# Sharing image 0's float32 tap loads between the sync and GpSimd DMA queues

A Trainium2 kernel in raw Bass, reviewed for correctness before it was run.

## The reference

~~~python
import numpy as np
import jax
import jax.numpy as jnp
def _softmax(x, axis=-1):
    return jax.nn.softmax(x, axis=axis)
def _gelu(x):
    return jax.nn.gelu(x, approximate=True)
def _silu(x):
    return jax.nn.silu(x)
def _sigmoid(x):
    return jax.nn.sigmoid(x)
def _layernorm(x, axis=-1, eps=1e-05):
    m = jnp.mean(x, axis=axis, keepdims=True)
    v = jnp.var(x, axis=axis, keepdims=True)
    return (x - m) / jnp.sqrt(v + eps)
def _scatter_add(tgt, idx, src, axis=0):
    return tgt.at[idx].add(src)
def _segment_sum(src, seg, n):
    return jax.ops.segment_sum(src, seg, n)
kernel_name = 'mk_conv_seq_d2_conv_nhwc64_r4_99efa2'
def setup_inputs(seed: int=0):
    np.random.seed(seed)
    _w = jnp.asarray
    def _rec_inputs():
        import jax
        import jax.numpy as jnp
        _gk = jax.random.key(seed)
        x = -0.0003929 + 0.9999 * jax.random.normal(jax.random.fold_in(_gk, 1), (4, 64, 64, 16), jnp.float32)
        return x
    x = _rec_inputs()
    def _L0_conv_setup():
        import jax, jax.numpy as jnp
        import numpy as np
        from jax import lax
        DIM = 16
        HID = 32
        EPS = 0.001
        def _ln(x, g, b):
            mu = jnp.mean(x, axis=-1, keepdims=True)
            var = jnp.mean(jnp.square(x - mu), axis=-1, keepdims=True)
            return (x - mu) * lax.rsqrt(var + EPS) * g + b
        def _pw(x, w, b):
            return jnp.einsum('bhwc,cd->bhwd', x, w) + b
        key = jax.random.key(seed)
        ks = jax.random.split(key, 12)
        s = lambda fi, fo: (2.0 / (fi + fo)) ** 0.5
        inp = {'x': jax.random.normal(ks[0], (4, 64, 64, DIM), dtype=jnp.float32), 'g1': jnp.ones((DIM,), jnp.float32), 'b1': jnp.zeros((DIM,), jnp.float32), 'g2': jnp.ones((DIM,), jnp.float32), 'b2': jnp.zeros((DIM,), jnp.float32), 'w_te': jax.random.normal(ks[1], (DIM, HID), jnp.float32) * s(DIM, HID), 'b_te': jnp.zeros((HID,), jnp.float32), 'w_fc': jax.random.normal(ks[2], (2 * HID, 2 * HID), jnp.float32) * s(2 * HID, 2 * HID), 'b_fc': jnp.zeros((2 * HID,), jnp.float32), 'w_tp': jax.random.normal(ks[3], (HID, DIM), jnp.float32) * s(HID, DIM), 'b_tp': jnp.zeros((DIM,), jnp.float32), 'w_fe': jax.random.normal(ks[4], (DIM, HID), jnp.float32) * s(DIM, HID), 'b_fe': jnp.zeros((HID,), jnp.float32), 'w_dw': jax.random.normal(ks[5], (3, 3, 1, HID), jnp.float32) * 0.1, 'b_dw': jnp.zeros((HID,), jnp.float32), 'w_fp': jax.random.normal(ks[6], (HID, DIM), jnp.float32) * s(HID, DIM), 'b_fp': jnp.zeros((DIM,), jnp.float32)}
        return inp
    _L0_conv_all = _L0_conv_setup()
    _L0_conv_in = {k: v for k, v in _L0_conv_all.items() if k in ('g1', 'b1', 'g2', 'b2', 'w_te', 'b_te', 'w_fc', 'b_fc', 'w_tp', 'b_tp', 'w_fe', 'b_fe', 'w_dw', 'b_dw', 'w_fp', 'b_fp')}
    del _L0_conv_all
    def _L1_conv_setup():
        import jax, jax.numpy as jnp
        import numpy as np
        from jax import lax
        HEADS = 2
        PATCH = 8
        DIM = 16
        HID = DIM * 6 * HEADS
        EPS = 1e-06
        def layernorm(x, scale, bias):
            m = jnp.mean(x, axis=-1, keepdims=True)
            v = jnp.var(x, axis=-1, keepdims=True)
            return (x - m) * lax.rsqrt(v + EPS) * scale + bias
        def x_to_patch(x, heads, p):
            n, H, W, C = x.shape
            c, h, w = (C // heads, H // p, W // p)
            x = x.reshape(n, h, p, w, p, c, heads)
            return x.transpose(0, 6, 5, 1, 3, 2, 4)
        def patch_to_x(xp):
            n, heads, c, h, w, p1, p2 = xp.shape
            x = xp.transpose(0, 3, 5, 4, 6, 2, 1)
            return x.reshape(n, h * p1, w * p2, c * heads)
        key = jax.random.key(seed)
        ks = jax.random.split(key, 8)
        x = jax.random.normal(ks[0], (1, 48, 48, DIM), jnp.float32)
        w_hidden = jax.random.normal(ks[1], (DIM, HID), jnp.float32) / np.sqrt(DIM)
        w_qkv = jax.random.normal(ks[2], (3, 3, HID, HID), jnp.float32) / np.sqrt(9 * HID)
        w_out = jax.random.normal(ks[3], (2 * DIM * HEADS, DIM), jnp.float32) / np.sqrt(2 * DIM * HEADS)
        ln1_scale = 1.0 + 0.02 * jax.random.normal(ks[4], (DIM,), jnp.float32)
        ln1_bias = 0.02 * jax.random.normal(ks[5], (DIM,), jnp.float32)
        ln2_scale = 1.0 + 0.02 * jax.random.normal(ks[6], (2 * DIM * HEADS,), jnp.float32)
        ln2_bias = 0.02 * jax.random.normal(ks[7], (2 * DIM * HEADS,), jnp.float32)
        return {'x': x, 'w_hidden': w_hidden, 'w_qkv': w_qkv, 'w_out': w_out, 'ln1_scale': ln1_scale, 'ln1_bias': ln1_bias, 'ln2_scale': ln2_scale, 'ln2_bias': ln2_bias}
    _L1_conv_all = _L1_conv_setup()
    _L1_conv_in = {k: v for k, v in _L1_conv_all.items() if k in ('w_hidden', 'w_qkv', 'w_out', 'ln1_scale', 'ln1_bias', 'ln2_scale', 'ln2_bias')}
    del _L1_conv_all
    return {'x': x, 'L0_conv_g1': _L0_conv_in['g1'], 'L0_conv_b1': _L0_conv_in['b1'], 'L0_conv_g2': _L0_conv_in['g2'], 'L0_conv_b2': _L0_conv_in['b2'], 'L0_conv_w_te': _L0_conv_in['w_te'], 'L0_conv_b_te': _L0_conv_in['b_te'], 'L0_conv_w_fc': _L0_conv_in['w_fc'], 'L0_conv_b_fc': _L0_conv_in['b_fc'], 'L0_conv_w_tp': _L0_conv_in['w_tp'], 'L0_conv_b_tp': _L0_conv_in['b_tp'], 'L0_conv_w_fe': _L0_conv_in['w_fe'], 'L0_conv_b_fe': _L0_conv_in['b_fe'], 'L0_conv_w_dw': _L0_conv_in['w_dw'], 'L0_conv_b_dw': _L0_conv_in['b_dw'], 'L0_conv_w_fp': _L0_conv_in['w_fp'], 'L0_conv_b_fp': _L0_conv_in['b_fp'], 'L1_conv_w_hidden': _L1_conv_in['w_hidden'], 'L1_conv_w_qkv': _L1_conv_in['w_qkv'], 'L1_conv_w_out': _L1_conv_in['w_out'], 'L1_conv_ln1_scale': _L1_conv_in['ln1_scale'], 'L1_conv_ln1_bias': _L1_conv_in['ln1_bias'], 'L1_conv_ln2_scale': _L1_conv_in['ln2_scale'], 'L1_conv_ln2_bias': _L1_conv_in['ln2_bias']}
def reference(x, L0_conv_g1, L0_conv_b1, L0_conv_g2, L0_conv_b2, L0_conv_w_te, L0_conv_b_te, L0_conv_w_fc, L0_conv_b_fc, L0_conv_w_tp, L0_conv_b_tp, L0_conv_w_fe, L0_conv_b_fe, L0_conv_w_dw, L0_conv_b_dw, L0_conv_w_fp, L0_conv_b_fp, L1_conv_w_hidden, L1_conv_w_qkv, L1_conv_w_out, L1_conv_ln1_scale, L1_conv_ln1_bias, L1_conv_ln2_scale, L1_conv_ln2_bias):
    import jax
    import jax.numpy as jnp
    def _L0_conv_ref(x, g1, b1, g2, b2, w_te, b_te, w_fc, b_fc, w_tp, b_tp, w_fe, b_fe, w_dw, b_dw, w_fp, b_fp):
        import jax, jax.numpy as jnp
        import numpy as np
        from jax import lax
        DIM = 16
        HID = 32
        EPS = 0.001
        def _ln(x, g, b):
            mu = jnp.mean(x, axis=-1, keepdims=True)
            var = jnp.mean(jnp.square(x - mu), axis=-1, keepdims=True)
            return (x - mu) * lax.rsqrt(var + EPS) * g + b
        def _pw(x, w, b):
            return jnp.einsum('bhwc,cd->bhwd', x, w) + b
        h = _pw(_ln(x, g1, b1), w_te, b_te)
        F = jnp.fft.fft2(h.astype(jnp.complex64), axes=(1, 2))
        fr = jnp.concatenate([jnp.real(F), jnp.imag(F)], axis=-1)
        fc = jax.nn.gelu(_pw(fr, w_fc, b_fc), approximate=False)
        re, im = (fc[..., :HID], fc[..., HID:])
        sp = jnp.real(jnp.fft.ifft2(re + 1j * im, axes=(1, 2)))
        x1 = x + _pw(sp, w_tp, b_tp)
        h2 = _pw(_ln(x1, g2, b2), w_fe, b_fe)
        d = lax.conv_general_dilated(h2, w_dw, window_strides=(1, 1), padding='SAME', dimension_numbers=('NHWC', 'HWIO', 'NHWC'), feature_group_count=HID) + b_dw
        d = jax.nn.gelu(d, approximate=False)
        return x1 + _pw(d, w_fp, b_fp)
    def _L1_conv_ref(x, w_hidden, w_qkv, w_out, ln1_scale, ln1_bias, ln2_scale, ln2_bias):
        import jax, jax.numpy as jnp
        import numpy as np
        from jax import lax
        HEADS = 2
        PATCH = 8
        DIM = 16
        HID = DIM * 6 * HEADS
        EPS = 1e-06
        def layernorm(x, scale, bias):
            m = jnp.mean(x, axis=-1, keepdims=True)
            v = jnp.var(x, axis=-1, keepdims=True)
            return (x - m) * lax.rsqrt(v + EPS) * scale + bias
        def x_to_patch(x, heads, p):
            n, H, W, C = x.shape
            c, h, w = (C // heads, H // p, W // p)
            x = x.reshape(n, h, p, w, p, c, heads)
            return x.transpose(0, 6, 5, 1, 3, 2, 4)
        def patch_to_x(xp):
            n, heads, c, h, w, p1, p2 = xp.shape
            x = xp.transpose(0, 3, 5, 4, 6, 2, 1)
            return x.reshape(n, h * p1, w * p2, c * heads)
        xn = layernorm(x, ln1_scale, ln1_bias)
        hidden = jnp.einsum('nhwc,co->nhwo', xn, w_hidden)
        qkv = lax.conv_general_dilated(hidden, w_qkv, window_strides=(1, 1), padding='SAME', dimension_numbers=('NHWC', 'HWIO', 'NHWC'))
        q, k, v = jnp.split(qkv, 3, axis=-1)
        qp = x_to_patch(q, HEADS, PATCH)
        kp = x_to_patch(k, HEADS, PATCH)
        out = jnp.fft.irfft2(jnp.fft.rfft2(qp) * jnp.fft.rfft2(kp), s=(PATCH, PATCH))
        out = patch_to_x(out)
        out = layernorm(out, ln2_scale, ln2_bias)
        out = v * out
        out = jnp.einsum('nhwc,co->nhwo', out, w_out)
        return out + x
    def _gn(v, G=32, eps=1e-05):
        B_, H_, W_, C_ = v.shape
        g = v.reshape(B_, H_, W_, G, C_ // G)
        m = jnp.mean(g, axis=(1, 2, 4), keepdims=True)
        s = jnp.var(g, axis=(1, 2, 4), keepdims=True)
        return ((g - m) / jnp.sqrt(s + eps)).reshape(v.shape)
    def _ln_c(v, eps=1e-06):
        m = jnp.mean(v, axis=-1, keepdims=True)
        s = jnp.var(v, axis=-1, keepdims=True)
        return (v - m) / jnp.sqrt(s + eps)
    def _ln_t(v, eps=1e-05):
        m = jnp.mean(v, axis=-1, keepdims=True)
        s = jnp.var(v, axis=-1, keepdims=True)
        return (v - m) / jnp.sqrt(s + eps)
    def _to_tokens(v):
        B_, H_, W_, C_ = v.shape
        return v.reshape(B_, H_ * W_, C_)
    def _from_tokens(t, like):
        return t.reshape(like.shape)
    x = _L0_conv_ref(x, L0_conv_g1, L0_conv_b1, L0_conv_g2, L0_conv_b2, L0_conv_w_te, L0_conv_b_te, L0_conv_w_fc, L0_conv_b_fc, L0_conv_w_tp, L0_conv_b_tp, L0_conv_w_fe, L0_conv_b_fe, L0_conv_w_dw, L0_conv_b_dw, L0_conv_w_fp, L0_conv_b_fp)
    x = _L1_conv_ref(x, L1_conv_w_hidden, L1_conv_w_qkv, L1_conv_w_out, L1_conv_ln1_scale, L1_conv_ln1_bias, L1_conv_ln2_scale, L1_conv_ln2_bias)
    return x
_drawn_inputs = setup_inputs
def setup_inputs(seed=0):
    import zlib
    import numpy as np
    out = dict(_drawn_inputs(seed))
    spreads = {'L0_conv_g1': (1.0, 0.2),
     'L0_conv_b1': (0.0, 0.1),
     'L0_conv_g2': (1.0, 0.2),
     'L0_conv_b2': (0.0, 0.283),
     'L0_conv_b_te': (0.0, 0.1),
     'L0_conv_b_fc': (0.0, 0.8),
     'L0_conv_b_tp': (0.0, 0.1),
     'L0_conv_b_fe': (0.0, 0.1),
     'L0_conv_b_dw': (0.0, 0.1),
     'L0_conv_b_fp': (0.0, 0.1)}
    factors = {'L1_conv_ln2_scale': 3.846, 'L1_conv_ln2_bias': 4.116}
    for name, (base, spread) in spreads.items():
        noise = np.random.default_rng([zlib.crc32(name.encode()), seed]).standard_normal(out[name].shape)
        drawn = base * np.exp(spread * noise) if base else spread * noise
        out[name] = jnp.asarray(drawn.astype(out[name].dtype))
    for name, factor in factors.items():
        out[name] = (out[name] * factor).astype(out[name].dtype)
    return out
~~~

## The kernel before

This version passed the check below.

Parts that the change does not touch are left out, as marked.

~~~python
from contextlib import ExitStack
import numpy as np
import concourse.bass as bass
from concourse import mybir
F32, BF16 = mybir.dt.float32, mybir.dt.bfloat16
ACT = mybir.ActivationFunctionType
ALU = mybir.AluOpType
AX = mybir.AxisListType
P = 128
NB, S, C = 4, 64, 16
G2 = NB // 2
H0 = 32
U = S // 2 + 1
S2 = S + 2
HID = 192
CH = HID // 3
SL, NC = 32, 30
TAPS = 9
SLOTS = 8 + 2
FULL = P // C
UV = U * S
EPS0, EPS1 = 1e-3, 1e-6
NX = 4
NW = S // NX
WJ = NX + 2
KW = WJ * C + WJ
WARM = 7
FPN = 96
def columns(*sizes):
    at, place = 0, {}
    for name, n in sizes:
        place[name] = (at, at + n)
        at += n
    return place, at
FIRST, NFIRST = columns(("f1c", 2 * U), ("f1s", 2 * U), ("mask", 2 * NB), ("sign", 1))
MORE, NMORE = columns(("dre", S), ("dim", S), ("selre", S), ("selim", S), ("ev", 2 * S), ("e2re", P), ("e2im", P), ("ident", P),
                      ("dq", P), ("inv", P), ("mean", 2 * C))
TAPC, NTAPC = columns(("rep", KW), ("onessel", KW), ("one1", KW))
SPLIT = [(d, w) for w in range(3) for d in range(3) if (d, w) != (2, 2)]
VECS = "b_te b1 g1 b_fc g2 b2 b_dw ln2_scale ln2_bias ln1_scale ln1_bias".split()
WTS, NWTS = columns(("teT", NB * C), ("te", H0), ("fc", 4 * H0), ("fc2", 4 * H0), ("vecs", len(VECS)), ("tp", 2 * C), ("fe", H0),
                    ("bfe", H0), ("dw", 3 * NX * H0), ("wfp", FPN), ("wo", 2 * C), ("b_tp", C), ("b_fp", C), ("hid", 2 * H0))
def constants():
    first, more, taps = np.zeros((P, NFIRST)), np.zeros((P, NMORE)), np.zeros((C, NTAPC))
    def put(name, a):
        for place, k in ((FIRST, first), (MORE, more), (TAPC, taps)):
            if name in place:
                lo, hi = place[name]
                k[:a.shape[0], lo:hi] = a.reshape(a.shape[0], hi - lo)
    n = np.arange(S)
    th = 2 * np.pi * np.outer(n, np.arange(U)) / S
    eye2 = np.eye(2)
    put("f1c", np.einsum("ab,yu->aybu", eye2, np.cos(th)).reshape(P, 2 * U))
    put("f1s", np.einsum("ab,yu->aybu", eye2, -np.sin(th)).reshape(P, 2 * U))
    ph = 2 * np.pi * np.outer(n, n) / S
    co, si = np.cos(ph), np.sin(ph)
    put("dre", np.concatenate([co, si]))
    put("dim", np.concatenate([-si, co]))
    mask = np.zeros((2, NB, C, 2, NB))
    for b in range(NB):
        mask[:, b, :, 0, b] = 1
        mask[0, b, :, 1, b] = 1
        mask[1, b, :, 1, b] = -1
    put("mask", mask.reshape(P, 2 * NB))
    sign = np.ones((P, 1))
    sign[3 * H0:] = -1
    put("sign", sign)
    sel = np.zeros((2, NB, 2, C, NB, C))
    for r in range(2):
        for b in range(NB):
            sel[r, b, r, :, b, :] = np.eye(C)
    put("selre", sel[0].reshape(P, S))
    put("selim", sel[1].reshape(P, S))
    put("ev", np.block([[co, si], [-si, co]]))
    w = np.zeros(S)
    w[:U] = 2
# ... lines 77 to 103 left out
    put("rep", np.concatenate([np.tile(np.eye(C), (1, WJ)), np.zeros((C, WJ))], 1))
    put("onessel", np.concatenate([np.zeros((C, WJ * C)), np.ones((C, WJ))], 1))
    put("one1", np.concatenate([np.zeros((1, WJ * C)), np.ones((1, WJ))], 1))
    ones = np.zeros((WJ, NW, NB, S2))
    for j in range(WJ):
        for t in range(NW):
# ... lines 110 to 112 left out
def laid_out(i):
    w = np.zeros((P, NWTS), np.float32)
    def put(name, a, row=0, at=0):
        lo = WTS[name][0] + at
        w[row:row + a.shape[0], lo:lo + a.shape[1]] = a
    for b in range(NB):
        put("teT", i["L0_conv_w_te"].T, at=C * b)
    put("te", i["L0_conv_w_te"])
    for r in range(2):
        put("fc", i["L0_conv_w_fc"][H0 * r:H0 * r + H0], at=2 * H0 * r)
        put("fc2", i["L0_conv_w_fc"][0:H0], at=2 * H0 * r)
    copies = {"g1": 8, "b_fc": 2, "b_dw": 4, "ln2_scale": 2, "ln2_bias": 2, "ln1_scale": 8, "ln1_bias": 8}
    for n, v in enumerate(VECS):
        a = i[("L1_conv_" if v.startswith("ln") else "L0_conv_") + v]
        put("vecs", np.tile(a, copies.get(v, 1))[:, None], at=n)
    for q in range(4):
# ... lines 129 to 133 left out
    put("bfe", i["L0_conv_b_fe"][None])
    for dy in range(3):
        for xx in range(NX):
            for dx in range(3):
                j = xx + dx
                for row, n in ((j * C, C), (WJ * C + j, 1)):
                    put("dw", np.broadcast_to(i["L0_conv_w_dw"][dy, dx], (n, H0)), row, H0 * (NX * dy + xx))
    put("b_tp", np.broadcast_to(i["L0_conv_b_tp"], (P, C)))
    put("b_fp", np.broadcast_to(i["L0_conv_b_fp"], (P, C)))
    for q in range(2):
        put("hid", i["L1_conv_w_hidden"][:, 96 * q:96 * q + 96].T, at=H0 * q)
    wq = i["L1_conv_w_qkv"].transpose(2, 1, 0, 3).reshape(2, HID // 2, TAPS * HID).transpose(1, 0, 2)
    return w, np.ascontiguousarray(wq)
def two_blocks(nc, x, weights, wqkv, first, more, taps, ones_rows, out):
    with ExitStack() as ctx:
        def sb(name, shape, dtype=F32):
            return ctx.enter_context(nc.sbuf_tensor(name, shape, dtype))
        def sem(name):
            return ctx.enter_context(nc.semaphore(name))
        bank = [ctx.enter_context(nc.psum_tensor(f"bank{i}", [P, 512], F32)) for i in range(8)]
        padded = nc.dram_tensor("padded", (SLOTS, C, NB, 8 * S2), F32, kind="Internal").ap()
        parts = nc.dram_tensor("parts", (NB, 8, 3, C, 8 * S2), BF16, kind="Internal").ap()
# ... lines 156 to 168 left out
        sq = sb("sq", [P, G2, S, C])
        zp = sb("zp", [P, G2, S2, C])
        st = sb("st", [P, G2, 4, S])
        spec = sb("spec", [P, 2 * UV])
        f1 = spec[:, 0:UV].rearrange("p (u b c) -> p u b c", u=U, b=NB)
        hc = spec[:, UV:2 * UV]
        tr = sb("tr", [P, G2, 2, 10, S2])
        UW = S * S2
        arena = sb("arena", [P, 4 * UW])
# ... lines 178 to 180 left out
        yy = arena[:, 10368:10368 + 4096].rearrange("p (j q r x) -> p j q r x", j=8, q=4, r=2)
        uw = arena[:, 0:NW * NB * S2].rearrange("p (t b y) -> p t b y", t=NW, b=NB)
        gd = arena[:, 4224:4224 + NW * NB * S].rearrange("p (t b y) -> p t b y", t=NW, b=NB)
        ui = arena[:, :].rearrange("p (i z n) -> p i z n", i=2, z=2)[:, :, 0, :].rearrange("p i (x t y) -> p i x t y", x=8, t=8)
        ui9 = arena[:, 3 * UW:4 * UW].bitcast(BF16).rearrange("p (i x t y) -> p i x t y", i=2, x=8, t=8)
        smix = sb("smix", [P, 2 * NB])
        wmix1 = sb("wmix1", [P, NB, 2, 2 * H0])
        hb = sb("hb", [H0, 2])
        wmix2 = sb("wmix2", [P, 2 * C])
        feg = sb("feg", [C, H0])
        brep = sb("brep", [C, KW])
        wdw = sb("wdw", [KW, 3, NX, H0])
        wq = sb("wq", [HID // 2, 2, TAPS, HID])
        wfold = x2[:, 0, :, :].rearrange("p x c -> p (x c)")[:, 0:2 * HID]
        w9 = sb("w9", [C, 2, HID])
        w9s = sb("w9s", [C, 3, HID], BF16)
        wc = sb("wc", [P, HID])
        wc9 = sb("wc9", [P, HID], BF16)
        tr9 = sb("tr9", [P, 2, 3, 10, S2], BF16)
        wo1 = sb("wo1", [P, 2 * C])
        wo2 = sb("wo2", [P, 2 * C])
        eps = sb("eps", [P, 2 + 10])
        tile = sb("tile", [P, 2, 4, P])
        tile9 = sb("tile9", [P, 2, 4, P], BF16)
        qk = sb("qk", [P, 2, 2, 4, CH])
        kh = sb("kh", [P, 2, 4, 3, SL])
        tp = sb("tp", [P, 2, 2, 4, 2, SL])
        pr = sb("pr", [P, 2, 4, 2, SL])
        prt = sb("prt", [P, 2, 2 * P])
        four = lambda a: a.rearrange("p (i k n) -> p i k n", i=2, k=4)
        vs, os_ = four(spec[:, 0:2048]), four(spec[:, UV:UV + 2048])
        oq = four(sq[:, :, :, :].rearrange("p g x c -> p (g x c)"))
        vo = four(zp[:, :, :, :].rearrange("p g x c -> p (g x c)")[:, 0:2048])
        stt = x1[:, :, :, :].rearrange("p g x c -> p (g x c)").rearrange("p (s n) -> p s n", s=8)
        ot = xt
        ld_x0, ld_x1, ld_first, ld_more, ld_taps, ld_w, ld_q, ld_ones = map(
            sem, "ld_x0 ld_x1 ld_first ld_more ld_taps ld_w ld_q ld_ones".split())
        ready0, zero9, tr_zero = sem("ready0"), sem("zero9"), sem("tr_zero")
        smix_done, te_mm, dw_w_mm, wc_mm, wfold_ready, w9_ready, w9_split, wc_ld = map(
            sem, "smix_done te_mm dw_w_mm wc_mm wfold_ready w9_ready w9_split wc_ld".split())
        fe_ready, mix_ready, wdw_ready, wo_ready = map(sem, "fe_ready mix_ready wdw_ready wo_ready".split())
        chain, act_chain, pool_chain = sem("chain"), sem("act_chain"), sem("pool_chain")
        centred, squared, var_sum, sd_done, z_done = map(sem, "centred squared var_sum sd_done z_done".split())
        f1_mm, f1_dve, f1_act, f2_mm, f2_ev = map(sem, "f1_mm f1_dve f1_act f2_mm f2_ev".split())
        m1_mm, gelu1, m2_mm, m2_ev, ht_mm, ht_ev = map(sem, "m1_mm gelu1 m2_mm m2_ev ht_mm ht_ev".split())
        i1_mm, i1_dve, i1_act, i2_mm, x1_done = map(sem, "i1_mm i1_dve i1_act i2_mm x1_done".split())
        xb_done, zp_zero, x1b_done, uw_zero = map(sem, "xb_done zp_zero x1b_done uw_zero".split())
        w_mm, w_act, w_dve = sem("w_mm"), sem("w_act"), sem("w_dve")
        dw_mm, gelu2, fp_mm, x2_done = sem("dw_mm"), sem("gelu2"), sem("fp_mm"), sem("x2_done")
        tr_mm, tr_ev = sem("tr_mm"), sem("tr_ev")
        st_dma = [sem(f"st_dma{g}") for g in range(G2)]
        st9_dma = [sem(f"st9_dma{b}") for b in range(NB)]
        part_act, part_dve = sem("part_act"), sem("part_dve")
        im_first, im_ld = sem("im_first"), [sem("im_ld0"), sem("im_ld1")]
        tiled, qk_mm, qk_ev, v_mm, v_ev = sem("tiled"), sem("qk_mm"), sem("qk_ev"), sem("v_mm"), sem("v_ev")
        f_mm, k_ev, prod, comb, p_mm, p_ev, o_mm, o_ev, osq, vo_done = map(
            sem, "f_mm k_ev prod comb p_mm p_ev o_mm o_ev osq vo_done".split())
        vo_last = sem("vo_last")
        s_mm, r_mm, r_act, r_var, r_sd, c_mm, ft_done, t_mm, out_add, out_st = map(
            sem, "s_mm r_mm r_act r_var r_sd c_mm ft_done t_mm out_add out_st".split())
        block = ctx.enter_context(nc.Block())
        def spans(n):
            return slice(512 * n, min(512 * n + 512, UV))
        def f1_bank(j):
            return bank[(0, 1, 2, 3, 4, 0, 1, 2)[j]]
        def f1_evac(copy, j):
            g, c4 = divmod(j, 4)
            src = f1_bank(j)[:, 0:4 * 2 * U].rearrange("p (c b u) -> p c b u", c=4, b=2)
            return copy(f1[:, :, 2 * g:2 * g + 2, 4 * c4:4 * c4 + 4].rearrange("p u b c -> p c b u"), src)
        def w_evac(copy, j):
            g, t4 = divmod(j, 4)
            src = bank[t4][0:WJ * C, :].rearrange("p (t b y) -> p t b y", t=4, b=2)
            return copy(uw[0:WJ * C, 4 * t4:4 * t4 + 4, 2 * g:2 * g + 2, 1:S + 1], src)
        def xs(h):
            return slice(S // 2 * h, S // 2 * (h + 1))
        def half_no(k, g, h):
            return 2 * (G2 * k + g) + h + 1
        def part_of(i, b2):
            return tr9[:, b2, i, 1:9, 1:S + 1]
        def left_of(g, b2):
            return xc[:, g].rearrange("p x c -> p (x c)").rearrange("p (b t y) -> p b t y", b=2, t=8)[:, b2]
        def tr_bank(g, i):
            return bank[(0, 6)[g] + i]
        def x1_bank(j):
            return bank[(4, 5, 2, 3)[j]]
        def unit_banks(u):
            return (bank[6], bank[7]) if u < 7 else (bank[0], bank[1])
        def token_bank(u, i):
            return bank[6 + i] if u < 7 else bank[3 + i]
        def gd_of(j):
            g, t4 = divmod(j, 4)
            return gd[:, 4 * t4:4 * t4 + 4, 2 * g:2 * g + 2, :]
        @block.sync
        def _(sp_):
            xin = x.rearrange("(g b) y x c -> g (b y) x c", g=G2)
            sp_.dma_start(xt[:, 0], xin[0]).then_inc(ld_x0, 16)
            sp_.dma_start(xt[:, 1], xin[1]).then_inc(ld_x1, 16)
            sp_.dma_start(km[:, :], more).then_inc(ld_more, 16)
            sp_.dma_start(wq[:, :, :, :].rearrange("p q t n -> p q (t n)"), wqkv).then_inc(ld_q, 16)
            sp_.wait_ge(wfold_ready, 1)
            for t in range(FULL):
                j, e = divmod(t, 2)
                sp_.dma_start(wc[C * t:C * t + C, :], wfold[32 * j:32 * j + C, HID * e:HID * e + HID]).then_inc(wc_ld, 16)
            sp_.wait_ge(w9_split, 1)
            for r, (_, part) in enumerate(SPLIT):
                sp_.dma_start(wc9[C * r:C * r + C, :], w9s[:, part, :]).then_inc(wc_ld, 16)
            sp_.wait_ge(m2_mm, 5)
            sp_.dma_start(uw[WJ * C:KW, :, :, :].rearrange("p t b y -> p (t b y)"), ones_rows).then_inc(ld_ones, 16)
            def store_padded(g):
                sp_.wait_ge(tr_ev, 2 * (g + 1))
                for s0, s1, lane, t0 in ((1, 9, 0, 1), (0, 1, 7, 0), (9, 10, 0, 2)):
                    sp_.dma_start(padded[s0:s1, :, 2 * g:2 * g + 2, :].rearrange("s c b n -> (s c) b n"),
                                  tr[C * lane:C * (lane + s1 - s0), g, :, t0:t0 + 8, :].rearrange("p b t y -> p b (t y)")).then_inc(st_dma[g], 16)
            def store_parts(b):
                sp_.wait_ge(part_dve, b + 3 + 2 * (b // 2))
                for s0, s1, lane, t0 in ((2, 9, 1, 1), (9, 10, 0, 2)):
                    for i in range(3):
                        sp_.dma_start(parts[b, s0 - 2:s1 - 2, i], tr9[C * lane:C * (lane + s1 - s0), b % 2, i, t0:t0 + 8, :]
                                      .rearrange("p t y -> p (t y)")).then_inc(st9_dma[b], 16)
            def load_taps(b, t0, t1, done):
                at, w = S2 * t0, S2 * (t1 - t0) - 2
                sp_.wait_ge(st_dma[b // 2], 16 * 3)
                for t in range(FULL):
                    dx, dy = divmod(t, 3)
                    dst = ui[C * t:C * t + C, 1 - b % 2].rearrange("p x t y -> p x (t y)")
                    sp_.dma_start(dst[:, :, at:at + w], padded[dx:dx + 8, :, b, dy + at:dy + at + w].rearrange("s c n -> c s n")).then_inc(done, 16)
            def load_last(b, t0, t1, done):
                at, w = S2 * t0, S2 * (t1 - t0) - 2
                sp_.wait_ge(st9_dma[b], 16 * 6)
                rows = parts[b].rearrange("s i c n -> (i c) s n")
                for row, n in ((0, 3 * C), (3 * C, 3 * C), (6 * C, 2 * C)):
                    dst = ui9[row:row + n, 1 - b % 2].rearrange("p x t y -> p x (t y)")
                    sp_.dma_start(dst[:, :, at:at + w], rows[0:n, :, 2 + at:2 + at + w]).then_inc(done, 16)
            store_padded(0)
            store_parts(0)
            load_taps(0, 0, 4, im_first)
            load_last(0, 0, 4, im_first)
            load_taps(0, 4, 8, im_ld[0])
            load_last(0, 4, 8, im_ld[0])
            store_parts(1)
            sp_.wait_ge(fp_mm, 8)
            load_taps(1, 0, 8, im_ld[1])
            load_last(1, 0, 8, im_ld[1])
            store_padded(1)
            for b in (2, 3):
                store_parts(b)
                sp_.wait_ge(tiled, 8 * (b - 1))
                load_taps(b, 0, 8, im_ld[b % 2])
                load_last(b, 0, 8, im_ld[b % 2])
            ov = out.rearrange("(g b) y x c -> g (b y) x c", g=G2)
            for u in range(8):
                g, q = divmod(u, 4)
                sp_.wait_ge(out_add, u + 1)
                sp_.dma_start(ov[g, 32 * q:32 * q + 32], ot[32 * q:32 * q + 32, g]).then_inc(out_st, 16)
            sp_.wait_ge(out_st, 16 * 8)
        @block.gpsimd
        def _(pool):
            pool.memset(eps[:, 0:1], EPS0).then_inc(ready0, 1)
            pool.memset(eps[:, 1:2], EPS1).then_inc(ready0, 1)
            pool.memset(ht[:, U:S, :], 0.0).then_inc(ready0, 1)
            pool.memset(zp[:, :, 0:S2:S2 - 1, :], 0.0).then_inc(zp_zero, 1)
            pool.wait_ge(ld_first, 16)
            pool.wait_ge(ld_w, 16)
            pool.tensor_scalar(smix[:, :], const("mask"), vec("g1"), None, ALU.mult).then_inc(smix_done, 1)
            pool.memset(tr[:, :, :, :, :], 0.0).then_inc(tr_zero, 1)
            pool.memset(tr9[:, :, :, :, :], 0.0).then_inc(zero9, 1)
            def per_channel(name):
                return const(name).rearrange("p (a c) -> p a c", a=1).broadcast_to([P, S // 2, C])
            pool_links = [0]
            def pool_link(ins_):
                ins_.then_inc(pool_chain, 1)
                pool_links[0] += 1
                pool.wait_ge(pool_chain, pool_links[0])
            def split(left, a, part, signal):
                pool_link(pool.tensor_copy(part[0], a))
                pool_link(pool.tensor_tensor(left, a, part[0], ALU.subtract))
                pool_link(pool.tensor_copy(part[1], left))
                pool.tensor_tensor(part[2], left, part[1], ALU.subtract).then_inc(signal, 1)
            pool.wait_ge(w9_ready, 1)
            split(w9[:, 1, :], w9[:, 0, :], [w9s[:, i, :] for i in range(3)], w9_split)
            for g in range(G2):
                for h in range(2):
                    pool.wait_ge(centred, half_no(0, g, h))
                    pool.tensor_tensor(xt[:, g, xs(h)], xt[:, g, xs(h)], per_channel("b_tp"), ALU.add).then_inc(xb_done, 1)
            pool.wait_ge(m2_mm, 5)
            pool.memset(uw[0:WJ * C, :, :, 0:S2:S2 - 1], 0.0).then_inc(uw_zero, 1)
            for g in range(G2):
                for h in range(2):
                    pool.wait_ge(centred, half_no(1, g, h))
                    pool.tensor_tensor(x1[:, g, xs(h)], x1[:, g, xs(h)], per_channel("b_fp"), ALU.add).then_inc(x1b_done, 1)
            def times_v(m):
                u, k = divmod(m, 4)
                pool.wait_ge(o_ev, m + 1)
                if u >= 2:
                    pool.wait_ge(r_mm, u - 1)
                pool.tensor_tensor(vo[:, u % 2, k, :], vs[:, u % 2, k, :], os_[:, u % 2, k, :], ALU.mult).then_inc(vo_done, 1)
            for m in range(32):
                pool.wait_ge(prod, m + 1)
                if m >= 2:
                    pool.wait_ge(p_mm, m - 1)
                t, o = tp[:, m % 2], pr[:, m % 2]
                pool.tensor_tensor(o[:, :, 0, 0:NC], t[:, 0, :, 0, 0:NC], t[:, 0, :, 1, 0:NC], ALU.subtract)
                pool.tensor_tensor(o[:, :, 1, 0:NC], t[:, 1, :, 0, 0:NC], t[:, 1, :, 1, 0:NC], ALU.add)
                pool.tensor_copy(o[:, :, :, NC:SL], t[:, 0, :, :, NC:SL]).then_inc(comb, 1)
                if m >= 2:
                    times_v(m - 2)
        @block.scalar
        def _(act):
            act.dma_start(kf[:, :], first).then_inc(ld_first, 16)
            act.dma_start(wt[:, :], weights).then_inc(ld_w, 16)
            act.dma_start(kt[:, :], taps).then_inc(ld_taps, 16)
            tables = []
            def load_table(func):
                act.activation(eps[:, 2 + len(tables):3 + len(tables)], eps[:, 0:1], func)
                tables.append(func)
            def square(k, g, halves=(0, 1)):
                for h in halves:
                    act.wait_ge(centred, half_no(k, g, h))
                    act.activation(sq[:, g, xs(h)], xc[:, g, xs(h)], ACT.Square).then_inc(squared, 1)
            def deviation(k, g, halves=(0, 1)):
                for h in halves:
                    act.wait_ge(var_sum, half_no(k, g, h))
                    act.activation(st[:, g, 2, xs(h)], st[:, g, 1, xs(h)], ACT.Sqrt, bias=eps[:, k // 2:k // 2 + 1],
                                   scale=1.0 / C).then_inc(sd_done, 1)
            def part(g, i, b2):
                if i == 0:
                    act.wait_ge(zero9, 1)
                    act.wait_ge(tr_ev, 2 * g + 2)
                    if g == 1:
                        act.wait_ge(st9_dma[b2], 16 * 6)
                    act.copy(part_of(0, b2), tr[:, g, b2, 1:9, 1:S + 1]).then_inc(part_act, 1)
                else:
                    act.wait_ge(part_dve, 4 * g + b2 + 1)
                    act.copy(part_of(1, b2), left_of(g, b2)).then_inc(part_act, 1)
            act.wait_ge(ready0, 2)
            load_table(ACT.Sqrt)
            square(0, 0)
            deviation(0, 0)
            square(0, 1)
            deviation(0, 1)
            for j in (1, 3):
                act.wait_ge(f1_mm, j + 1)
                f1_evac(act.copy, j).then_inc(f1_act, 1)
            act.wait_ge(ld_w, 16)
            act.wait_ge(ld_taps, 16)
# ... lines 426 to 492 left out
            for n in range(32 + 8):
# ... lines 494 to 496 left out
                if n < 32:
                    u, k = divmod(n, 4)
                    act.wait_ge(qk_mm, n + 1)
                    if n >= 2:
# ... lines 501 to 522 left out
                if 0 <= m < 32:
                    u, k = divmod(m, 4)
                    act.wait_ge(o_mm, m + 1)
                    if u >= 2:
# ... lines 527 to 531 left out
                if n < 32:
                    u, k = divmod(n, 4)
                    act.wait_ge(v_mm, n + 1)
                    if u >= 2:
# ... lines 536 to 546 left out
        def _(dve):
            done = [0]
            def link(ins_):
                ins_.then_inc(chain, 1)
                done[0] += 1
                dve.wait_ge(chain, done[0])
            def bc(a):
                return a.rearrange("p (x a) -> p x a", a=1).broadcast_to([P, S // 2, C])
# ... lines 555 to 558 left out
            def variance(k, g):
                for h in range(2):
                    dve.wait_ge(squared, half_no(k, g, h))
                    dve.tensor_reduce(out=st[:, g, 1, xs(h)], in_=sq[:, g, xs(h)], axis=AX.X, op=ALU.add).then_inc(var_sum, 1)
            def normalise(k, g, dst):
                for h in range(2):
                    dve.wait_ge(sd_done, half_no(k, g, h))
                    link(dve.reciprocal(st[:, g, 3, xs(h)], st[:, g, 2, xs(h)]))
                    dve.tensor_tensor(dst[:, xs(h)], xc[:, g, xs(h)], bc(st[:, g, 3, xs(h)]), ALU.mult).then_inc(z_done, 1)
            def split(g):
                dve.wait_ge(tr_mm, 2 * g + 2)
# ... lines 570 to 601 left out
                    m = n - 1
                    w = spans(m).stop - spans(m).start
                    dve.wait_ge(ht_mm, m + 1)
                    dve.tensor_copy(ht[:, 8 * m:8 * m + w // S, :].rearrange("p u n -> p (u n)"),
                                    bank[2 + m % 2][:, 0:w]).then_inc(ht_ev, 1)
            for j in (0, 2):
                dve.wait_ge(i1_mm, j + 1)
                dve.tensor_copy(yy[:, j].rearrange("p q r x -> p (q r x)"), bank[j][:, :]).then_inc(i1_dve, 1)
            dve.wait_ge(dw_w_mm, 1)
            dve.tensor_tensor(wdw[:, :, :, :].rearrange("p a b h -> p (a b) h"), const("dw", KW).rearrange("p (a h) -> p a h", h=H0),
                              bank[6][0:KW, 0:H0].rearrange("p (a h) -> p a h", a=1).broadcast_to([KW, 3 * NX, H0]), ALU.mult).then_inc(wdw_ready, 1)
            for g in range(G2):
                dve.wait_ge(xb_done, 2 * g + 2)
                for xh in range(2):
                    j = 2 * g + xh
                    cols = slice(32 * xh, 32 * xh + 32)
                    dve.wait_ge(i2_mm, j + 1)
                    o = dve.tensor_tensor(x1[:, g, cols, :], x1_bank(j)[:, :].rearrange("p (c x) -> p x c", c=C),
                                          xt[:, g, cols, :], ALU.add)
                    o.then_inc(x1_done, 1)
                    dve.wait_ge(x1_done, j + 1)
                    centre(g, xh, x1)
                if g == 0:
                    dve.wait_ge(zp_zero, 1)
                variance(1, g)
                normalise(1, g, zp[:, g, 1:S + 1])
            dve.wait_ge(wc_ld, 16 * (FULL + len(SPLIT)))
            for g in range(G2):
                for j in range(4 * g, 4 * g + 4):
                    t4 = j % 4
                    tx = lambda a: a[:, g, 16 * t4:16 * t4 + 16, :].rearrange("p (t x) c -> p t (x c)", t=4)
                    if t4 == 0:
                        dve.wait_ge(x1b_done, 2 * g + 1)
                    if t4 == 2:
                        dve.wait_ge(x1b_done, 2 * g + 2)
                    dve.wait_ge(fp_mm, j + 1)
                    dve.tensor_tensor(tx(x2), bank[j][:, 0:4 * FPN].rearrange("p (t n) -> p t n", t=4)[:, :, 0:NX * C],
                                      tx(x1), ALU.add).then_inc(x2_done, 1)
                    if j % 2 == 1:
                        dve.wait_ge(x2_done, j + 1)
                        centre(g, t4 // 2, x2)
                variance(2, g)
                normalise(2, g, xc[:, g])
                if g == 0:
                    for j in (6, 7):
                        dve.wait_ge(w_mm, j + 1)
                        w_evac(dve.tensor_copy, j).then_inc(w_dve, 1)
                    dve.wait_ge(tr_zero, 1)
                    bordered(0)
                    split(0)
            def gather(n):
                u, k = divmod(n, 4)
                b, yh = divmod(u, 2)
                if n == 0:
                    dve.wait_ge(im_first, 16 * (FULL + 3))
                if n == 2 or n % 8 == 0 and n > 0:
                    dve.wait_ge(im_ld[b % 2], 16 * (FULL + 3) * (b // 2 + 1))
                if n >= 2:
                    dve.wait_ge(v_mm, n - 1)
                for dst, src in ((tile, ui), (tile9, ui9)):
                    for h in range(2):
                        a = src[:, 1 - b % 2, :, 2 * k + h, 32 * yh:32 * yh + 32].rearrange("p x (t y) -> p t x y", t=2)
                        o = dve.tensor_copy(dst[:, n % 2, h::2].rearrange("p t (x y) -> p t x y", x=8), a)
                o.then_inc(tiled, 1)
            def add_result(u):
                g, q = divmod(u, 4)
                rows = slice(32 * q, 32 * q + 32)
                for i in range(2):
                    dve.wait_ge(t_mm, 2 * u + i + 1)
                    res = lambda a: a[rows, g].rearrange("p (k e) c -> p k e c", k=8)[:, :, 4 * i:4 * i + 4, :]
                    o = dve.tensor_tensor(res(ot), token_bank(u, i)[0:32, :].rearrange("p (e k c) -> p k e c", e=4, k=8),
                                          res(x2), ALU.add)
                o.then_inc(out_add, 1)
            gather(0)
            for n in range(32 + 11):
                if n == 7:
                    split(1)
                if n + 1 < 32:
                    gather(n + 1)
                if n == 0:
                    bordered(1)
                if n in (33, 34):
                    m = n - 3
                    dve.wait_ge(o_ev, m + 1)
                    dve.tensor_tensor(vo[:, 1, m % 4, :], vs[:, 1, m % 4, :], os_[:, 1, m % 4, :], ALU.mult).then_inc(vo_last, 1)
                m = n - 1
                if 0 <= m < 32:
                    dve.wait_ge(k_ev, m + 1)
                    if m >= 2:
                        dve.wait_ge(comb, m - 1)
                    for e in range(2):
                        o = dve.tensor_tensor(tp[:, m % 2, e].rearrange("p a r s -> p a (r s)"),
                                              bank[3][:, 0:256].rearrange("p (a n) -> p a n", a=4),
                                              kh[:, m % 2, :, e:e + 2, :].rearrange("p a r s -> p a (r s)"), ALU.mult)
                    o.then_inc(prod, 1)
                if n >= 8 and (n - 8) % 4 == 0 and (n - 8) // 4 < 8:
                    u = (n - 8) // 4
                    dve.wait_ge(r_sd, u + 1)
                    link(dve.reciprocal(stt[:, 5, :], stt[:, 3, :]))
                    link(dve.tensor_tensor(stt[:, 6, :], stt[:, 4, :], stt[:, 5, :], ALU.mult))
                if n >= 8 and (n - 8) % 4 == 0 and (n - 8) // 4 < 8:
                    u = (n - 8) // 4
                    dve.wait_ge(c_mm, u + 1)
                    txy = lambda a: a.rearrange("p (t x y) -> p t x y", t=2, x=8)
                    dve.tensor_tensor(stt[:, 7, :].rearrange("p (x t y) -> p t x y", t=2, x=8), txy(unit_banks(u)[0][:, 0:256]),
                                      txy(stt[:, 6, :]), ALU.add).then_inc(ft_done, 1)
                if n == 35:
                    add_result(6)
                if n >= 7 and (n - 7) % 4 == 0 and (n - 7) // 4 < 8:
                    u = (n - 7) // 4
                    dve.wait_ge(r_act, u + 1)
# ... lines 713 to 720 left out
        def _(pe):
# ... lines 722 to 738 left out
            def conv_weights():
# ... lines 740 to 745 left out
                for q in range(2):
                    last = mm(bank[5][0:32, 0:HID], hid[:, q, :], wq[:, q, FULL, :], start=(q == 0), stop=(q == 1))
                last.then_inc(wc_mm, 1)
            pe.wait_ge(ld_first, 16)
            for j in range(8):
                g, c4 = divmod(j, 4)
                if j == 4:
                    conv_weights()
# ... lines 754 to 794 left out
            for n in range(5):
                w = spans(n).stop - spans(n).start
                pe.wait_ge(f2_ev, 5 if n == 0 else n + 1)
                for b in range(NB):
                    if n >= 1:
# ... lines 800 to 847 left out
            def depthwise(j):
                g, t4 = divmod(j, 4)
                if g == 0:
                    pe.wait_ge(w_act, t4 + 1)
                    pe.wait_ge(x1_done, 2)
                    pe.wait_ge(wdw_ready, 1)
                else:
                    if t4 < 2:
                        pe.wait_ge(w_act, j + 1)
                    else:
                        pe.wait_ge(w_dve, t4 - 1)
                    pe.wait_ge(gelu2, j - 3)
                for dy in range(3):
                    last = mm(bank[4 + t4][:, :], wdw[:, dy].rearrange("p x h -> p (x h)"), uw[0:KW, 4 * t4:4 * t4 + 4, 2 * g:2 * g + 2, dy:dy + S],
                              start=(dy == 0), stop=(dy == 2))
                last.then_inc(dw_mm, 1)
            def project(j):
                g, t4 = divmod(j, 4)
                pe.wait_ge(gelu2, j + 1)
                if j in (2, 3):
# ... lines 868 to 904 left out
            def unit_products(src, u, ks):
                r0, r1 = unit_banks(u)
                dst, lo, w = {id(os_): (r0, 0, const("mean")), id(oq): (r0, 256, const("mean")),
                              id(vs): (r1, 256, wo1[:, :]), id(vo): (r1, 0, wo1[:, :])}[id(src)]
                for k in ks:
                    last = mm(dst[32 * k:32 * k + 32, lo:lo + 256], w, src[:, u % 2, k, :], start=True, stop=True)
                return last
            def to_tokens(u):
# ... lines 913 to 919 left out
            pe.wait_ge(wo_ready, 2)
            pe.wait_ge(wc_ld, 16 * (FULL + len(SPLIT)))
            for n in range(32 + 11):
                if n < 32:
                    u, k = divmod(n, 4)
                    b, yh = divmod(u, 2)
                    pe.wait_ge(tiled, n + 1)
                    if n >= 2:
# ... lines 928 to 971 left out
                if n >= 7 and (n - 7) % 4 == 0 and (n - 7) // 4 < 7:
                    u = (n - 7) // 4
                    if u == 0:
                        pe.wait_ge(tr_ev, 4)
                    else:
                        pe.wait_ge(out_add, u)
                    pe.wait_ge(o_ev, 4 * u + 4)
# ... lines 979 to 1006 left out
_INS = ['x', 'L0_conv_g1', 'L0_conv_b1', 'L0_conv_g2', 'L0_conv_b2', 'L0_conv_w_te', 'L0_conv_b_te', 'L0_conv_w_fc',
# ... lines 1008 to 1010 left out
def kernel(**inputs):
# ... lines 1012 to 1018 left out
    args = [nc.dram_tensor(name, a.shape, F32, kind="ExternalInput").ap() for name, a in arrays.items()]
    out = nc.dram_tensor("out", (NB, S, S, C), F32, kind="ExternalOutput").ap()
# ... lines 1021 to 1024 left out
~~~

## The change

The first image's im2col loads stand between the stored padded map and the first gather, and one queue issues all of them. The change lifts `load_taps` to block level with a queue argument and a choice of taps. For image 0, GpSimd then issues taps 0 to 2 of both halves while the sync queue issues taps 3 to 7 and the bf16 remainder. GpSimd's transfers count on a new semaphore, `im_shared`, and the gather's thresholds are adjusted to match.

~~~diff
--- before.py
+++ after.py
@@ -18,8 +18,9 @@
 TAPS = 9
 SLOTS = 8 + 2
 FULL = P // C
 UV = U * S
+SHARE = 3
 EPS0, EPS1 = 1e-3, 1e-6
 NX = 4
 NW = S // NX
 WJ = NX + 2
@@ -231,8 +232,9 @@
         st_dma = [sem(f"st_dma{g}") for g in range(G2)]
         st9_dma = [sem(f"st9_dma{b}") for b in range(NB)]
         part_act, part_dve = sem("part_act"), sem("part_dve")
         im_first, im_ld = sem("im_first"), [sem("im_ld0"), sem("im_ld1")]
+        im_shared = sem("im_shared")
         tiled, qk_mm, qk_ev, v_mm, v_ev = sem("tiled"), sem("qk_mm"), sem("qk_ev"), sem("v_mm"), sem("v_ev")
         f_mm, k_ev, prod, comb, p_mm, p_ev, o_mm, o_ev, osq, vo_done = map(
             sem, "f_mm k_ev prod comb p_mm p_ev o_mm o_ev osq vo_done".split())
         vo_last = sem("vo_last")
@@ -269,8 +271,15 @@
             return bank[6 + i] if u < 7 else bank[3 + i]
         def gd_of(j):
             g, t4 = divmod(j, 4)
             return gd[:, 4 * t4:4 * t4 + 4, 2 * g:2 * g + 2, :]
+        def load_taps(queue, b, t0, t1, done, these=range(FULL)):
+            at, w = S2 * t0, S2 * (t1 - t0) - 2
+            queue.wait_ge(st_dma[b // 2], 16 * 3)
+            for t in these:
+                dx, dy = divmod(t, 3)
+                dst = ui[C * t:C * t + C, 1 - b % 2].rearrange("p x t y -> p x (t y)")
+                queue.dma_start(dst[:, :, at:at + w], padded[dx:dx + 8, :, b, dy + at:dy + at + w].rearrange("s c n -> c s n")).then_inc(done, 16)
         @block.sync
         def _(sp_):
             xin = x.rearrange("(g b) y x c -> g (b y) x c", g=G2)
             sp_.dma_start(xt[:, 0], xin[0]).then_inc(ld_x0, 16)
@@ -296,15 +305,8 @@
                 for s0, s1, lane, t0 in ((2, 9, 1, 1), (9, 10, 0, 2)):
                     for i in range(3):
                         sp_.dma_start(parts[b, s0 - 2:s1 - 2, i], tr9[C * lane:C * (lane + s1 - s0), b % 2, i, t0:t0 + 8, :]
                                       .rearrange("p t y -> p (t y)")).then_inc(st9_dma[b], 16)
-            def load_taps(b, t0, t1, done):
-                at, w = S2 * t0, S2 * (t1 - t0) - 2
-                sp_.wait_ge(st_dma[b // 2], 16 * 3)
-                for t in range(FULL):
-                    dx, dy = divmod(t, 3)
-                    dst = ui[C * t:C * t + C, 1 - b % 2].rearrange("p x t y -> p x (t y)")
-                    sp_.dma_start(dst[:, :, at:at + w], padded[dx:dx + 8, :, b, dy + at:dy + at + w].rearrange("s c n -> c s n")).then_inc(done, 16)
             def load_last(b, t0, t1, done):
                 at, w = S2 * t0, S2 * (t1 - t0) - 2
                 sp_.wait_ge(st9_dma[b], 16 * 6)
                 rows = parts[b].rearrange("s i c n -> (i c) s n")
@@ -312,21 +314,21 @@
                     dst = ui9[row:row + n, 1 - b % 2].rearrange("p x t y -> p x (t y)")
                     sp_.dma_start(dst[:, :, at:at + w], rows[0:n, :, 2 + at:2 + at + w]).then_inc(done, 16)
             store_padded(0)
             store_parts(0)
-            load_taps(0, 0, 4, im_first)
+            load_taps(sp_, 0, 0, 4, im_first, range(SHARE, FULL))
             load_last(0, 0, 4, im_first)
-            load_taps(0, 4, 8, im_ld[0])
+            load_taps(sp_, 0, 4, 8, im_ld[0], range(SHARE, FULL))
             load_last(0, 4, 8, im_ld[0])
             store_parts(1)
             sp_.wait_ge(fp_mm, 8)
-            load_taps(1, 0, 8, im_ld[1])
+            load_taps(sp_, 1, 0, 8, im_ld[1])
             load_last(1, 0, 8, im_ld[1])
             store_padded(1)
             for b in (2, 3):
                 store_parts(b)
                 sp_.wait_ge(tiled, 8 * (b - 1))
-                load_taps(b, 0, 8, im_ld[b % 2])
+                load_taps(sp_, b, 0, 8, im_ld[b % 2])
                 load_last(b, 0, 8, im_ld[b % 2])
             ov = out.rearrange("(g b) y x c -> g (b y) x c", g=G2)
             for u in range(8):
                 g, q = divmod(u, 4)
@@ -367,8 +369,10 @@
             for g in range(G2):
                 for h in range(2):
                     pool.wait_ge(centred, half_no(1, g, h))
                     pool.tensor_tensor(x1[:, g, xs(h)], x1[:, g, xs(h)], per_channel("b_fp"), ALU.add).then_inc(x1b_done, 1)
+            load_taps(pool, 0, 0, 4, im_shared, range(SHARE))
+            load_taps(pool, 0, 4, 8, im_shared, range(SHARE))
             def times_v(m):
                 u, k = divmod(m, 4)
                 pool.wait_ge(o_ev, m + 1)
                 if u >= 2:
@@ -652,11 +656,14 @@
             def gather(n):
                 u, k = divmod(n, 4)
                 b, yh = divmod(u, 2)
                 if n == 0:
-                    dve.wait_ge(im_first, 16 * (FULL + 3))
+                    dve.wait_ge(im_first, 16 * (FULL - SHARE + 3))
+                    dve.wait_ge(im_shared, 16 * SHARE)
                 if n == 2 or n % 8 == 0 and n > 0:
-                    dve.wait_ge(im_ld[b % 2], 16 * (FULL + 3) * (b // 2 + 1))
+                    dve.wait_ge(im_ld[b % 2], 16 * ((FULL + 3) * (b // 2 + 1) - (SHARE if b % 2 == 0 else 0)))
+                if n == 2:
+                    dve.wait_ge(im_shared, 2 * 16 * SHARE)
                 if n >= 2:
                     dve.wait_ge(v_mm, n - 1)
                 for dst, src in ((tile, ui), (tile9, ui9)):
                     for h in range(2):
~~~

## The check

The check is the build for the chip, then a run in the instruction-level simulator with its race detector on. The run must end, and the outputs must be finite and agree with the reference within bounds. The ways it can end:

A. it passes
B. a data race: two accesses to the same memory (SBUF, PSUM or DRAM) that nothing orders, a PSUM bank conflict among them
C. a semaphore race: a wait that different increments can meet, or an increment or clear that is not ordered with a wait and can change what the wait sees
D. deadlock or hang: instructions wait on each other for ever, whether the build finds the cycle, the simulator stops, or the run times out
E. NaN or inf turns up in an output or on the way
F. wrong values: finite, but they differ from the reference by more than the check allows
G. a read of memory that was never written or still holds another tile's data, or an access out of bounds
H. the build refuses the kernel: no space, an operand or instruction that the hardware rules do not allow, or a check of the builder such as low-precision accumulation
I. the chip stops the program with an error

## The review, before the run

**Least trusted place: `im_shared`.** GpSimd runs two calls back to back:

`load_taps(pool, 0, 0, 4, im_shared, range(SHARE))`
`load_taps(pool, 0, 4, 8, im_shared, range(SHARE))`

With `SHARE = 3` that is six DMAs of +16 each, 96 in all. The only wait inside each call is `queue.wait_ge(st_dma[b // 2], 16 * 3)`. It is already met when the second call starts, so all six can be in flight together.

The vector engine waits at two levels. At n = 0 it runs `dve.wait_ge(im_shared, 16 * SHARE)`, which is 48. At n = 2 it runs `dve.wait_ge(im_shared, 2 * 16 * SHARE)`, which is 96.

The level 96 is sound, because it needs every increment. The level 48 is meant to say that the three transfers of rows t = 0..3 have landed. Any 48 of the 96 possible increments satisfy it, for example two first-half DMAs plus one second-half DMA, or partial counts from all six.

Issue on one queue does not fix completion order. The Trainium skill's page "DMA: Bandwidth & Descriptors" says that each of up to 16 engines adds its own +1. It also says that two DMAs in flight on one semaphore can fill each other's count, and it asks for one semaphore per in-flight slot.

If the wait passes early, `gather(0)` reads `ui[:, 1, :, 0:2, ...]` on partitions 0..47 while a tap may still be arriving. `gather(1)` has no further load wait and reads rows 2 and 3 in the same way.

The sync side avoids this: its first half uses `im_first` and its second half `im_ld[0]`. The earlier passing code likewise kept separate counts for the stores that it waited for in parts (`st_dma[g]`, `st9_dma[b]`). `wc_ld` and `out_st` are awaited only at their totals.

**Other counts.**
- `im_first`: 5 taps + 3 last = 8 DMAs, 128. The wait is 16·(8−3+3) = 128. Safe.
- `im_ld[0]`: image 0 gives 128 and the n = 2 wait is 16·(11−3) = 128. Image 2 adds 176 to reach 304, and the n = 16 wait is 16·(22−3) = 304. Image 2's issue waits for `tiled` at 8, after the n = 2 wait. Safe.
- `im_ld[1]`: 176 at n = 8 and 352 at n = 24, unchanged. Safe.

**Buffer reuse.** `ui[1]` is arena columns 8448..12672 and overlaps `yy` (from 10368). GpSimd waits for the three `st_dma[0]` stores. Those follow `tr_ev` ≥ 2, which depends on the normalised x2. The vector engine reaches x2 only after waiting `i2_mm` up to 4, so the inverse-transform reads of `yy` are over. `uw` and `gd` end below 8448. Safe on the visible code.

**DRAM source.** GpSimd reads `padded` for image 0 only after 16·3 on `st_dma[0]`. `store_padded(1)` writes images 2 and 3, which are disjoint. Safe.

**Destinations.** GpSimd fills partitions 0..47 and sync fills 48..127. The two column ranges, 0..262 and 264..526, do not overlap. Image 2 overwrites `ui[1]` only after `tiled` ≥ 8, which follows the full count of 96. Safe.

**Deadlock.** GpSimd posts `w9_split`, `xb_done`, `x1b_done` and `tr_zero` before it blocks on `st_dma[0]`. The path to that store needs no later GpSimd work. `prod` and `comb` begin afterwards. Safe.

**Build and numerics.** The transfers are plain float32 copies with no cast, and their shapes and access patterns are unchanged. Once landed, the values are the same as before. One more semaphore is a small addition.

The ambiguous count at n = 0 is the open fault. The race detector should report the semaphore wait itself. A report of the DMA write against the gather read is the less likely form.

A 5%, B 9%, C 81%, D 1%, E 1%, F 1%, G 1%, H 1%, I 0%.

Forecast: C

## The result

The version failed with a semaphore race.

~~~text
SemaphoreRace: DVE (I-1551) waits for semaphore $171 im_shared >= 48, which can be met by Pool (I-229) (incremented it to 16), Pool (I-230) (incremented it to 32), Pool (I-231) (incremented it to 48) and also by Pool (I-233) (incremented it to 64), Pool (I-234) (incremented it to 80), Pool (I-235) (incremented it to 96): on hardware the wait may pass after either.
~~~

## The repair

A later version passed the same check. Against the failing version:

~~~diff
--- before.py
+++ after.py
@@ -227,19 +227,19 @@
         i1_mm, i1_dve, i1_act, i2_mm, x1_done = map(sem, "i1_mm i1_dve i1_act i2_mm x1_done".split())
         xb_done, zp_zero, x1b_done, uw_zero = map(sem, "xb_done zp_zero x1b_done uw_zero".split())
         w_mm, w_act, w_dve = sem("w_mm"), sem("w_act"), sem("w_dve")
         dw_mm, gelu2, fp_mm, x2_done = sem("dw_mm"), sem("gelu2"), sem("fp_mm"), sem("x2_done")
         tr_mm, tr_ev = sem("tr_mm"), sem("tr_ev")
         st_dma = [sem(f"st_dma{g}") for g in range(G2)]
         st9_dma = [sem(f"st9_dma{b}") for b in range(NB)]
         part_act, part_dve = sem("part_act"), sem("part_dve")
         im_first, im_ld = sem("im_first"), [sem("im_ld0"), sem("im_ld1")]
-        im_shared = sem("im_shared")
+        im_shared = [sem("im_shared0"), sem("im_shared1")]
         tiled, qk_mm, qk_ev, v_mm, v_ev = sem("tiled"), sem("qk_mm"), sem("qk_ev"), sem("v_mm"), sem("v_ev")
         f_mm, k_ev, prod, comb, p_mm, p_ev, o_mm, o_ev, osq, vo_done = map(
             sem, "f_mm k_ev prod comb p_mm p_ev o_mm o_ev osq vo_done".split())
         vo_last = sem("vo_last")
         s_mm, r_mm, r_act, r_var, r_sd, c_mm, ft_done, t_mm, out_add, out_st = map(
             sem, "s_mm r_mm r_act r_var r_sd c_mm ft_done t_mm out_add out_st".split())
         block = ctx.enter_context(nc.Block())
         def spans(n):
             return slice(512 * n, min(512 * n + 512, UV))
@@ -364,20 +364,20 @@
                 for h in range(2):
                     pool.wait_ge(centred, half_no(0, g, h))
                     pool.tensor_tensor(xt[:, g, xs(h)], xt[:, g, xs(h)], per_channel("b_tp"), ALU.add).then_inc(xb_done, 1)
             pool.wait_ge(m2_mm, 5)
             pool.memset(uw[0:WJ * C, :, :, 0:S2:S2 - 1], 0.0).then_inc(uw_zero, 1)
             for g in range(G2):
                 for h in range(2):
                     pool.wait_ge(centred, half_no(1, g, h))
                     pool.tensor_tensor(x1[:, g, xs(h)], x1[:, g, xs(h)], per_channel("b_fp"), ALU.add).then_inc(x1b_done, 1)
-            load_taps(pool, 0, 0, 4, im_shared, range(SHARE))
-            load_taps(pool, 0, 4, 8, im_shared, range(SHARE))
+            load_taps(pool, 0, 0, 4, im_shared[0], range(SHARE))
+            load_taps(pool, 0, 4, 8, im_shared[1], range(SHARE))
             def times_v(m):
                 u, k = divmod(m, 4)
                 pool.wait_ge(o_ev, m + 1)
                 if u >= 2:
                     pool.wait_ge(r_mm, u - 1)
                 pool.tensor_tensor(vo[:, u % 2, k, :], vs[:, u % 2, k, :], os_[:, u % 2, k, :], ALU.mult).then_inc(vo_done, 1)
             for m in range(32):
                 pool.wait_ge(prod, m + 1)
                 if m >= 2:
@@ -652,23 +652,23 @@
                         w_evac(dve.tensor_copy, j).then_inc(w_dve, 1)
                     dve.wait_ge(tr_zero, 1)
                     bordered(0)
                     split(0)
             def gather(n):
                 u, k = divmod(n, 4)
                 b, yh = divmod(u, 2)
                 if n == 0:
                     dve.wait_ge(im_first, 16 * (FULL - SHARE + 3))
-                    dve.wait_ge(im_shared, 16 * SHARE)
+                    dve.wait_ge(im_shared[0], 16 * SHARE)
                 if n == 2 or n % 8 == 0 and n > 0:
                     dve.wait_ge(im_ld[b % 2], 16 * ((FULL + 3) * (b // 2 + 1) - (SHARE if b % 2 == 0 else 0)))
                 if n == 2:
-                    dve.wait_ge(im_shared, 2 * 16 * SHARE)
+                    dve.wait_ge(im_shared[1], 16 * SHARE)
                 if n >= 2:
                     dve.wait_ge(v_mm, n - 1)
                 for dst, src in ((tile, ui), (tile9, ui9)):
                     for h in range(2):
                         a = src[:, 1 - b % 2, :, 2 * k + h, 32 * yh:32 * yh + 32].rearrange("p x (t y) -> p t x y", t=2)
                         o = dve.tensor_copy(dst[:, n % 2, h::2].rearrange("p t (x y) -> p t x y", x=8), a)
                 o.then_inc(tiled, 1)
             def add_result(u):
                 g, q = divmod(u, 4)
~~~

## Why

The new semaphore `im_shared` carries two groups of transfers, and one of its two waits asks for only half of its total.

GpSimd issues image 0's shared taps with two calls in a row:

`load_taps(pool, 0, 0, 4, im_shared, range(SHARE))`
`load_taps(pool, 0, 4, 8, im_shared, range(SHARE))`

With `SHARE = 3`, each call starts three DMAs that end in `.then_inc(done, 16)`. In issue order the six bring `im_shared` to 16, 32, 48, 64, 80 and 96. The message gives the same list: I-229, I-230 and I-231 reach 48, and I-233, I-234 and I-235 go on to 96. So the first three are t = 0, 1, 2 of the first call and the last three are t = 0, 1, 2 of the second.

The only wait in each call is `queue.wait_ge(st_dma[b // 2], 16 * 3)`. Both calls have b = 0, so both ask that `st_dma[0]` be at 48. Once the first call has got past it, it is already met for the second. It speaks of the stores to `padded`, and says nothing of the first call's loads. GpSimd therefore starts the second three while the first three may still be in flight.

On the vector engine `gather(0)` has `dve.wait_ge(im_shared, 16 * SHARE)`, which is 48. The other wait, `dve.wait_ge(im_shared, 2 * 16 * SHARE)`, is 96, so I-1551, which waits for 48, is the one at n = 0. It is meant to say that columns 0..261 (of each x) of partitions 0..47 of image 0's `ui` have landed. Second-half transfers can supply part of the 48 in place of an unfinished first-half one, and nothing orders their increments after the wait. That is what the tool reports.

The wait for 96 needs all six increments, so it is not ambiguous. The message does not name it.

The repair makes `im_shared` a list of two semaphores. The first call counts on `im_shared[0]` and the second on `im_shared[1]`. Each semaphore now has three increments of 16 and one wait at its total of 48: `dve.wait_ge(im_shared[0], 16 * SHARE)` at n = 0 and `dve.wait_ge(im_shared[1], 16 * SHARE)` at n = 2. No second-half transfer can now help to meet the first wait. The n = 2 wait need not cover the first half again, because the same engine has already waited for it. This is a cure, since each wait now implies that its own three transfers have landed. Every line of the repair serves that split.

The rest of the change has no part in the fault. The hoisting of `load_taps`, the lowered `im_first` threshold of 16·(8−3+3) = 128 and the adjusted `im_ld` thresholds are all unchanged in the later version that passed.

Waiting for `2 * 16 * SHARE` already at n = 0 would also remove the ambiguity, but it would make the first gather wait for the second half (not run).

The evidence does not settle whether any gather in the failing run would have read a late tap, because only the race is shown and no output comparison. It also does not show whether sharing the queues saves time.

## On a chip

Yes, it could do harm. The Trainium skill's page "DMA: Bandwidth & Descriptors" states that each of up to 16 engines adds its own +1 as its share lands, and that stale partitions were observed on trn2 when two DMAs in flight shared a semaphore; here `gather(0)` and `gather(1)` could copy old arena contents on partitions 0..47 into `tile`, giving wrong values. This rests on that page and the code; this kernel was not run on a chip.

## The review in hindsight

The review named the fault and the letter. The deciding step was to set the two thresholds, 48 and 96, against all six increments and to ask what held the second three back. It saw that the one wait inside `load_taps` "is already met when the second call starts, so all six can be in flight together". It concluded that "Any 48 of the 96 possible increments satisfy it".

It also foresaw the form of the report, with the detector objecting to the wait itself and not to the write against the gather's read. The count of `im_ld[0]` was handled with the same care: its wait for 128 is also below the total of 304, and it was cleared because image 2's issue waits for `tiled`, which follows the n = 2 wait. That is the ordering `im_shared` lacked.

## What to carry to other kernels

When a stream of DMAs is moved to another queue and counted on one new semaphore, list every increment that can be in flight at each wait. At a wait below the total, check what keeps the later transfers from adding to the count before the earlier ones have landed, such as a start held back until that wait has passed or until the earlier transfers have completed; issue order on one queue does not provide this. If nothing does, give each separately awaited group its own semaphore and wait for its full count, as the passing version does with `im_shared[0]` and `im_shared[1]`.
